# A change to a kernel

A Trainium2 kernel in Tile for eight cores. Each change is traced through the code before it is run; then its result is given, and at the end why.

## The inputs

From the reference program:

~~~python
kernel_name = 'mk_xattn_ffn_d1_seqx_r8_38d9ca'
~~~

The reference program's inputs, by name, type and shape, before any split over the cores:

~~~text
x: bfloat16 [8, 256, 256]
ctx_2048: bfloat16 [8, 1601, 256]
L0_xattn_W_fc: bfloat16 [256, 256]
L0_xattn_b_fc: bfloat16 [256]
L0_xattn_W_q: bfloat16 [256, 256]
L0_xattn_b_q: bfloat16 [256]
L0_xattn_W_k: bfloat16 [256, 256]
L0_xattn_b_k: bfloat16 [256]
L0_xattn_W_v: bfloat16 [256, 256, 1, 1]
L0_xattn_b_v: bfloat16 [256]
L0_ffn_gate_w: bfloat16 [256, 8]
L0_ffn_base_gate_up: bfloat16 [256, 1024]
L0_ffn_base_down: bfloat16 [512, 256]
L0_ffn_expert_gate_up: bfloat16 [8, 256, 1024]
L0_ffn_expert_down: bfloat16 [8, 512, 256]
~~~

## The kernel

This version passes the check below.

~~~python
import concourse.tile as tile
from concourse import bass, mybir
from concourse.masks import make_identity
F32 = mybir.dt.float32
BF = mybir.dt.bfloat16
FH = mybir.dt.float16
I32 = mybir.dt.int32
ACT = mybir.ActivationFunctionType
OP = mybir.AluOpType
AX = mybir.AxisListType
P = 128
NK = 1601
NT = 13
NP = NT * P
CH = [(0, 3), (3, 7), (7, 11), (11, 13)]
NSUB = 384
H = 16
DG = 16
E = 8
MARGIN = 65.0
FLAGS = 2 * H * P
CORES = ("core_a", "core_b", "hbm")
def input_shard_spec():
    return {"x": (CORES, None, None), "ctx_2048": (CORES, None, None)}
def ktile(j):
    return (j * P, min(P, NK - j * P))
class Kern:
    def __init__(self, tc, ins, outs):
        self.tc, self.nc, self.ins, self.out = tc, tc.nc, ins, outs[0]
    def bank(self, shape, dt):
        return self.ps["m"].tile(shape, dt, name="m")
    def warm(self, n):
        nc = self.nc
        ps = self.bank([P, 512], F32)
        for _ in range(n):
            nc.tensor.matmul(ps[:], lhsT=self.z[:, 0:P], rhs=self.z[:], start=True, stop=True)
    def load(self):
        nc, ins, sb = self.nc, self.ins, self.const
        x, ctx = ins["x"], ins["ctx_2048"]
        row = lambda n: ins[n][:].rearrange("(o f) -> o f", o=1)
        def rows(n, eng, part=1):
            t = sb.tile([part, 256], BF, name=n)
            eng.dma_start(out=t[:], in_=row(n) if part == 1 else row(n).broadcast_to([part, 256]))
            return t
        def wt(n):
            w = sb.tile([P, 2, 256], BF, name=n)
            src = ins["L0_xattn_" + n]
            nc.sync.dma_start_transpose(out=w[:], in_=src[:, :, 0, 0] if n == "W_v" else src[:, :])
            return w
        self.x = sb.tile([P, 2, 256], BF, name="x_sb")
        nc.scalar.dma_start(out=self.x[:], in_=x[0].rearrange("(t p) f -> p t f", p=P))
        self.bfr = rows("L0_xattn_b_fc", nc.gpsimd)
        self.bkr = rows("L0_xattn_b_k", nc.scalar)
        self.bqr = rows("L0_xattn_b_q", nc.scalar)
        self.cT = [sb.tile([P, 2, 512], BF, name=f"cT{a}") for a in range(4)]
        def cload(a):
            j0, j1 = CH[a]
            n = min(j1 * P, NK - 1) - j0 * P
            nc.sync.dma_start_transpose(out=self.cT[a][:, :, 0:n], in_=ctx[0, j0 * P : j0 * P + n, :])
        self.wfT = wt("W_fc")
        cload(0)
        self.wk0 = wt("W_k")
        cload(1)
        self.wq0 = wt("W_q")
        cload(2)
        cload(3)
        self.wvT = wt("W_v")
        last = NK - 1 - CH[3][0] * P
        with nc.allow_non_contiguous_dma(reason="one key row"):
            nc.scalar.dma_start(out=self.cT[3][:, :, last], in_=ctx[0, NK - 1, :].rearrange("(c p) -> p c", p=P))
        self.bfb = sb.tile([P, 256], BF, name="bfb")
        nc.sync.dma_start(out=self.bfb[:], in_=row("L0_xattn_b_fc").broadcast_to([P, 256]))
        self.bvb = rows("L0_xattn_b_v", nc.sync, P)
        self.gw = sb.tile([64, 4, E], BF, name="gw")
        nc.sync.dma_start(out=self.gw[:], in_=ins["L0_ffn_gate_w"][:, :].rearrange("(c p) e -> p c e", p=64))
        self.wgu, self.wd = [], []
        for e in range(E + 1):
            gu = ins["L0_ffn_base_gate_up"][:, :] if e == 0 else ins["L0_ffn_expert_gate_up"][e - 1]
            dn = ins["L0_ffn_base_down"][:, :] if e == 0 else ins["L0_ffn_expert_down"][e - 1]
            a = sb.tile([P, 4, 512], BF, name=f"wgu{e}")
            for half in range(2):
                nc.sync.dma_start(out=a[64 * half : 64 * half + 64], in_=gu[:, 512 * half : 512 * half + 512].rearrange("(c p) f -> p c f", p=64))
            b = sb.tile([P, 4, 256], BF, name=f"wd{e}")
            nc.sync.dma_start(out=b[:], in_=dn.rearrange("(c p) f -> p c f", p=P))
            self.wgu.append(a)
            self.wd.append(b)
    def consts(self):
        nc, sb = self.nc, self.const
        self.idb = sb.tile([P, P], BF, name="idb")
        make_identity(nc, self.idb[:])
        self.idh = sb.tile([P, P], FH, name="idh")
        nc.gpsimd.tensor_copy(out=self.idh[:], in_=self.idb[:])
        self.onec = sb.tile([P, 1], BF, name="onec")
        nc.gpsimd.memset(self.onec[:], 1.0)
        self.one = sb.tile([1, 1], BF, name="one")
        nc.vector.memset(self.one[:], 1.0)
        self.wqT = sb.tile([P, 2, H, 32], BF, name="wqT")
        self.wkT = sb.tile([P, 2, H, 32], BF, name="wkT")
        self.bpad = sb.tile([1, 2, H, 32], BF, name="bpad")
        nc.vector.memzero(self.bpad[:])
        nc.vector.memset(self.bpad[:, 0, :, 16:17], 1.0)
        self.pm = sb.tile([P, 2], F32, name="pm")
        nc.vector.memset(self.pm[:], 0.0)
        for j in range(4):
            nc.vector.memset(self.pm[32 * j : 32 * j + 32, j % 2 : j % 2 + 1], 0.25)
        nc.vector.memzero(self.wkT[:])
        nc.vector.memzero(self.wqT[:])
    def consts2(self):
        nc, sb = self.nc, self.const
        self.kT = [sb.tile([P, NP], FH, name=f"kT{g}") for g in range(4)]
        for g in range(4):
            nc.gpsimd.memset(self.kT[g][:, NK:NP], 0.0)
        self.Mp = sb.tile([P, 2, 4, 320], FH, name="Mp")
        nc.gpsimd.memzero(self.Mp[:])
        self.V = [sb.tile([P, H, 17], FH, name=f"V{j}") for j in range(NT)]
        nc.gpsimd.memset(self.V[NT - 1][:], 0.0)
        for j in range(NT):
            n = min(P, NK - j * P)
            nc.gpsimd.memset(self.V[j][:n, :, 16:17], 1.0)
    def pad(self, src, dst):
        self.nc.gpsimd.tensor_copy(out=dst[:].rearrange("p c h d -> p (c h) d")[:, :, 0:16], in_=src[:].rearrange("p c (h d) -> p (c h) d", d=16))
    def biasfc(self):
        nc, sb = self.nc, self.const
        self.bc = sb.tile([P, 10], F32, name="bc")
        ps = self.bank([P, 2], F32)
        for oc in range(2):
            nc.tensor.matmul(ps[:, oc : oc + 1], lhsT=self.bfr[:, oc * P : (oc + 1) * P], rhs=self.one[:], start=True, stop=True)
        nc.scalar.copy(self.bc[:, 8:10], ps[:])
    def biaskq(self):
        nc, sb = self.nc, self.const
        ps = self.bank([P, 8], F32)
        for k in range(2):
            for g in range(4):
                nc.tensor.matmul(ps[:, k * 4 + g : k * 4 + g + 1], lhsT=self.bpad[:, k, g * 4 : g * 4 + 4, :].rearrange("p h d -> p (h d)"), rhs=self.one[:], start=True, stop=True)
        nc.scalar.copy(self.bc[:, 0:8], ps[:])
        self.bq2 = sb.tile([P, 4], F32, name="bq2")
        nc.vector.tensor_scalar(out=self.bq2[:], in0=self.bc[:, 4:8], scalar1=self.pm[:, 1:2], scalar2=None, op0=OP.mult)
    def norm(self, srcs, outs, nm):
        nc, sb = self.nc, self.small
        n = range(len(srcs))
        mv = [sb.tile([P, 2], F32, name=f"{nm}{k}mv") for k in n]
        y = [sb.tile([P, 1], F32, name=f"{nm}{k}y") for k in n]
        t = [sb.tile([P, 1], F32, name=f"{nm}{k}t") for k in n]
        for k in n:
            nc.vector.bn_aggr(out=mv[k][:], in_=srcs[k])
        v = [mv[k][:, 1:2] for k in n]
        for k in n:
            nc.vector.tensor_scalar(out=v[k], in0=v[k], scalar1=1e-5, scalar2=256.0, op0=OP.add, op1=OP.mult)
        for k in n:
            nc.vector.tensor_scalar(out=y[k][:].bitcast(I32), in0=v[k].bitcast(I32), scalar1=-0.5, scalar2=1597463007.0, op0=OP.mult, op1=OP.add)
        for c in (3.0, 12.0):
            for k in n:
                nc.vector.scalar_tensor_tensor(out=t[k][:], in0=y[k][:], scalar=v[k], in1=y[k][:], op0=OP.mult, op1=OP.mult)
            for k in n:
                nc.vector.scalar_tensor_tensor(out=y[k][:], in0=t[k][:], scalar=c, in1=y[k][:], op0=OP.subtract, op1=OP.mult)
        for k in n:
            src, out = outs[k]
            nc.vector.tensor_scalar(out=out, in0=src, scalar1=mv[k][:, 0:1], scalar2=y[k][:, 0:1], op0=OP.subtract, op1=OP.mult)
    def norm1(self):
        nc = self.nc
        self.r = self.const.tile([P, 2, 256], FH, name="r")
        st = [self.small.tile([P, 6], F32, name=f"l1{t}st") for t in range(2)]
        for t in range(2):
            nc.vector.bn_stats(out=st[t][:], in_=self.x[:, t, :])
        self.norm([st[t][:] for t in range(2)], [(self.x[:, t, :], self.r[:, t, :]) for t in range(2)], "l1")
    def rtrans(self):
        nc = self.nc
        ps = self.bank([P, 2, 256], FH)
        for c in range(2):
            for t in range(2):
                nc.tensor.transpose(ps[:, c, t * P : (t + 1) * P], self.r[:, t, c * P : (c + 1) * P], self.idh[:])
        self.rT = self.const.tile([P, 2, 256], FH, name="rT")
        nc.vector.tensor_copy(out=self.rT[:], in_=ps[:])
    def refs(self):
        nc = self.nc
        self.refT = self.const.tile([P, 2, 256], FH, name="refT")
        for oc in range(2):
            ps = self.bank([P, 256], F32)
            for ic in range(2):
                nc.tensor.matmul(ps[:], lhsT=self.wfT[:, ic, oc * P : (oc + 1) * P], rhs=self.rT[:, ic, :], start=ic == 0, stop=ic == 1)
            self.relu("av"[oc], self.refT[:, oc, :], ps[:], oc)
    def relu(self, eng, out, in_, oc):
        nc = self.nc
        if eng == "a":
            nc.scalar.activation(out, in_, ACT.Relu, bias=self.bc[:, 8 + oc : 9 + oc])
        else:
            nc.vector.tensor_scalar(out=out, in0=in_, scalar1=self.bc[:, 8 + oc : 9 + oc], scalar2=0.0, op0=OP.add, op1=OP.max)
    def qgroup(self, g):
        nc = self.nc
        ps = self.bank([P, 256], F32)
        for c in range(2):
            nc.tensor.matmul(ps[:], lhsT=self.wqT[:, c, g * 4 : g * 4 + 4, :].rearrange("p h d -> p (h d)"), rhs=self.refT[:, c, :], start=c == 0, stop=c == 1)
        q = self.const.tile([P, 2, 2, P], FH, name=f"q0{g}")
        src = ps[:].rearrange("p (t q) -> p t q", t=2)
        nc.vector.tensor_scalar(out=q[:, :, 0, :], in0=src, scalar1=self.bc[:, 4 + g : 5 + g], scalar2=self.pm[:, 0:1], op0=OP.add, op1=OP.mult)
        nc.scalar.activation(q[:, :, 1, :], src, ACT.Identity, bias=self.bq2[:, g : g + 1], scale=self.pm[:, 1:2])
        self.q0.append(q)
    def residual(self, t):
        nc, sb = self.nc, self.const
        ps = self.bank([P, 256], F32)
        for c in range(2):
            nc.tensor.matmul(ps[:], lhsT=self.rT[:, c, t * P : (t + 1) * P], rhs=self.wfT[:, c, :], start=c == 0, stop=c == 1)
        xb = sb.tile([P, 256], F32, name=f"xb{t}")
        nc.gpsimd.tensor_add(out=xb[:], in0=self.x[:, t, :], in1=self.bvb[:])
        xr = sb.tile([P, 256], F32, name=f"xr{t}")
        nc.vector.tensor_add(out=xr[:], in0=ps[:], in1=self.bfb[:])
        nc.vector.scalar_tensor_tensor(out=xr[:], in0=xr[:], scalar=0.0, in1=xb[:], op0=OP.max, op1=OP.add)
        self.xr[t] = xr
    def sup(self, a, engs="av"):
        nc = self.nc
        j0, j1 = CH[a]
        n = min(j1 * P, NK) - j0 * P
        sT = self.const.tile([P, 2, 512], FH, name=f"supT{a}")
        ps = self.ps["aff"].tile([P, 2, 512], F32, name="aff")
        for oc in range(2):
            for ic in range(2):
                nc.tensor.matmul(ps[:, oc, :n], lhsT=self.wfT[:, ic, oc * P : (oc + 1) * P], rhs=self.cT[a][:, ic, :n], start=ic == 0, stop=ic == 1)
        for oc in range(2):
            self.relu(engs[oc], sT[:, oc, :n], ps[:, oc, :n], oc)
        self.supT.append(sT)
    def kgroup(self, a, g, act=False):
        nc = self.nc
        j0, j1 = CH[a]
        k0, n = j0 * P, min(j1 * P, NK) - j0 * P
        ps = self.bank([P, 512], F32)
        for c in range(2):
            nc.tensor.matmul(ps[:, :n], lhsT=self.wkT[:, c, g * 4 : g * 4 + 4, :].rearrange("p h d -> p (h d)"), rhs=self.supT[a][:, c, :n], start=c == 0, stop=c == 1)
        if act:
            nc.scalar.activation(self.kT[g][:, k0 : k0 + n], ps[:, :n], ACT.Identity, bias=self.bc[:, g : g + 1])
        else:
            nc.vector.tensor_scalar(out=self.kT[g][:, k0 : k0 + n], in0=ps[:, :n], scalar1=self.bc[:, g : g + 1], scalar2=None, op0=OP.add)
    def values(self, j):
        nc = self.nc
        ps = self.bank([P, 2, 256], F32)
        js = range(j, min(j + 2, NT))
        for jj in js:
            w = min(P, NK - jj * P)
            a = next(a for a in range(4) if CH[a][0] <= jj < CH[a][1])
            for c in range(2):
                nc.tensor.matmul(ps[:w, jj - j, :], lhsT=self.supT[a][:, c, (jj - CH[a][0]) * P : (jj - CH[a][0]) * P + w], rhs=self.wvT[:, c, :], start=c == 0, stop=c == 1)
        for jj in js:
            w = min(P, NK - jj * P)
            nc.vector.tensor_copy(out=self.V[jj][:w, :, 0:16], in_=ps[:w, jj - j, :].rearrange("p (h d) -> p h d", d=16))
    def maxima(self, t, g, b):
        nc = self.nc
        if b == 0:
            self.nm[t, g] = self.small.tile([P, 2, 2], F32, name="nm", bufs=4)
        nm = self.nm[t, g]
        pr = [self.bank([P, 512], F32) for r in range(2)]
        for r in range(2):
            s = slice(64 * r, 64 * r + 64)
            nc.tensor.matmul(pr[r][:, :NSUB], lhsT=self.q0[g][s, t, b, :], rhs=self.kT[g][s, :NSUB], start=True, stop=True)
        for r in range(2):
            nc.vector.tensor_reduce(out=nm[:, b, r : r + 1], in_=pr[r][:, :NSUB], axis=AX.X, op=OP.max, negate=True)
        if b == 1:
            self.setshift(t, g, MARGIN)
    def setshift(self, t, g, margin):
        self.nc.vector.tensor_scalar(out=self.Mp[:, t, g, :].rearrange("p (b x) -> p b x", b=2)[:, :, 16:128:64], in0=self.nm[t, g][:], scalar1=-margin, scalar2=None, op0=OP.add)
    def shift(self, t, g):
        nc = self.nc
        ps = self.bank([P, 2, P], FH)
        for b in range(2):
            nc.tensor.transpose(ps[:, b, :], self.Mp[:, t, g, b * P : (b + 1) * P], self.idh[:])
        qb = self.const.tile([P, 2, P], FH, name=f"qb{t}{g}")
        nc.vector.tensor_add(out=qb[:], in0=ps[:], in1=self.q0[g][:, t, :, :])
        self.qb[t, g] = qb
    def unit(self, t, g, j0):
        nc = self.nc
        if j0 == 0:
            self.pt[t, g] = self.work.tile([P, NT, 4, P], BF, name="pt", bufs=4)
        pt, qb = self.pt[t, g], self.qb[t, g]
        nj = min(2, NT - j0)
        ps = self.ps["aff"].tile([P, 2, 2, 256], F32, name="aff")
        for j in range(j0, j0 + nj):
            for r in range(2):
                s = slice(64 * r, 64 * r + 64)
                nc.tensor.matmul(ps[:, r, j - j0, :], lhsT=self.kT[g][s, j * P : (j + 1) * P], rhs=qb[s].rearrange("p b q -> p (b q)"), start=True, stop=True)
        nc.scalar.activation(pt[:, j0 : j0 + nj].rearrange("p k (r b) q -> p r k (b q)", r=2), ps[:, :, :nj, :], ACT.Exp)
    def weigh(self, t, g, part):
        nc = self.nc
        pt = self.pt[t, g]
        if part == 0:
            self.acc = [self.bank([P, 4, 17], F32) for r in range(2)]
        for j in range(0, 7) if part == 0 else range(7, NT):
            for h in range(4):
                for r in range(2):
                    s = slice(64 * r, 64 * r + 64)
                    nc.tensor.matmul(self.acc[r][:, h, :], lhsT=pt[s, j, h, :], rhs=self.V[j][s, g * 4 + h, :], start=(j == 0 and h == 0), stop=(j == NT - 1), skip_group_check=True)
    def attn(self, t, g):
        nc, acc = self.nc, self.acc
        rec = self.small.tile([P, 4], F32, name="rec", bufs=4)
        at = self.small.tile([P, 4, 17], F32, name="at", bufs=2)
        nc.vector.tensor_copy(out=at[:], in_=acc[0][:])
        nc.vector.tensor_add(out=at[:], in0=at[:], in1=acc[1][:])
        nc.gpsimd.tensor_copy(out=self.S[:, t, g * 4 : g * 4 + 4], in_=at[:, :, 16])
        nc.vector.reciprocal(out=rec[:], in_=at[:, :, 16])
        nc.vector.tensor_mul(out=at[:, :, 0:16], in0=at[:, :, 0:16], in1=rec[:].unsqueeze(2).to_broadcast([P, 4, 16]))
        nc.vector.tensor_add(out=self.x1[t][:, g * 64 : (g + 1) * 64].rearrange("p (h d) -> p h d", d=16), in0=at[:, :, 0:16], in1=self.xr[t][:, g * 64 : (g + 1) * 64].rearrange("p (h d) -> p h d", d=16))
        if g == 0:
            self.st[t] = self.small.tile([P, 4, 6], F32, name=f"l2{t}st")
        nc.vector.bn_stats(out=self.st[t][:, g, :], in_=self.x1[t][:, g * 64 : (g + 1) * 64])
    def norm2(self, t):
        nc = self.nc
        h = self.work.tile([P, 4, 2, 64], FH, name="h", bufs=2)
        self.norm([self.st[t][:]], [(self.x1[t][:].rearrange("p (c k) -> p c k", c=4).unsqueeze(2).to_broadcast([P, 4, 2, 64]), h[:])], f"l2{t}")
        self.h[t] = h
    def check(self):
        nc, sb = self.nc, self.small
        ok = sb.tile([P, 2 * H], F32, name="ok")
        ok2 = sb.tile([P, 2 * H], F32, name="ok2")
        cb = sb.tile([P, 2 * H], BF, name="cb")
        s = self.S[:].rearrange("p t h -> p (t h)")
        nc.gpsimd.tensor_single_scalar(out=ok[:], in_=s, scalar=1e-30, op=OP.is_gt)
        nc.gpsimd.tensor_single_scalar(out=ok2[:], in_=s, scalar=1e33, op=OP.is_lt)
        nc.gpsimd.tensor_mul(out=cb[:], in0=ok[:], in1=ok2[:])
        ps = self.bank([1, 2 * H], F32)
        nc.tensor.matmul(ps[:], lhsT=self.onec[:], rhs=cb[:], start=True, stop=True)
        tot = sb.tile([1, 1], F32, name="tot")
        nc.vector.tensor_reduce(out=tot[:], in_=ps[:], axis=AX.X, op=OP.add)
        self.good = sb.tile([1, 1], I32, name="good")
        nc.gpsimd.tensor_copy(out=self.good[:], in_=tot[:])
    def redo(self):
        nc = self.nc
        for t in range(2):
            for g in range(4):
                part = self.small.tile([P, 4, 4], F32, name="part", bufs=2)
                nm = self.small.tile([P, 2, 2], F32, name="nm", bufs=4)
                for b in range(2):
                    for a in range(4):
                        k0, n = CH[a][0] * P, min(CH[a][1] * P, NK) - CH[a][0] * P
                        for r in range(2):
                            s = slice(64 * r, 64 * r + 64)
                            ps = self.bank([P, 512], F32)
                            nc.tensor.matmul(ps[:, :n], lhsT=self.q0[g][s, t, b, :], rhs=self.kT[g][s, k0 : k0 + n], start=True, stop=True)
                            nc.vector.tensor_reduce(out=part[:, 2 * b + r, a : a + 1], in_=ps[:, :n], axis=AX.X, op=OP.max)
                nc.vector.tensor_reduce(out=nm[:].rearrange("p b r -> p (b r)"), in_=part[:], axis=AX.X, op=OP.max, negate=True)
                self.nm[t, g] = nm
                self.setshift(t, g, 0.0)
                self.shift(t, g)
                for j in range(0, NT, 2):
                    self.unit(t, g, j)
                self.weigh(t, g, 0)
                self.weigh(t, g, 1)
                self.attn(t, g)
            self.norm2(t)
            self.htrans(t)
            for f in self.ffn(t):
                f()
    def htrans(self, t):
        nc, h = self.nc, self.h[t]
        ps = self.bank([P, 4, P], FH)
        for c in range(4):
            nc.tensor.transpose(ps[:, c, :], h[:, c].rearrange("p a k -> p (a k)"), self.idh[:])
        hT = self.work.tile([P, 4, P], FH, name="hT", bufs=2)
        nc.vector.tensor_copy(out=hT[:], in_=ps[:])
        self.hT[t] = hT
    def logits(self, t):
        nc = self.nc
        ps = self.bank([P, E], F32)
        for c in range(4):
            nc.tensor.matmul(ps[:], lhsT=self.hT[t][0:64, c, :], rhs=self.gw[:, c, :], start=c == 0, stop=c == 3)
        self.lg[t] = self.small.tile([P, E], F32, name=f"lg{t}")
        nc.vector.tensor_copy(out=self.lg[t][:], in_=ps[:])
    def route(self, t):
        nc, sb, lg = self.nc, self.small, self.lg[t]
        m8 = sb.tile([P, 8], F32, name=f"m8{t}")
        nc.vector.max(out=m8[:], in_=lg[:])
        c = 0.5 if t == 0 else 1.0
        d = sb.tile([P, 1], F32, name=f"d{t}")
        nc.vector.tensor_sub(out=d[:], in0=m8[:, 0:1], in1=m8[:, 1:2])
        nc.scalar.activation(d[:], d[:], ACT.Tanh, scale=0.5)
        w = sb.tile([P, 2], F32, name=f"w{t}")
        nc.vector.tensor_scalar(out=w[:, 0:1], in0=d[:], scalar1=c, scalar2=None, op0=OP.mult)
        nc.vector.tensor_scalar(out=w[:, 1:2], in0=d[:], scalar1=-0.5 * c, scalar2=0.5 * c, op0=OP.mult, op1=OP.add)
        cm = sb.tile([P, E], F32, name=f"cm{t}")
        c1 = sb.tile([P, E], F32, name=f"c1{t}")
        nc.vector.tensor_scalar(out=c1[:], in0=lg[:], scalar1=m8[:, 0:1], scalar2=w[:, 0:1], op0=OP.is_ge, op1=OP.mult)
        nc.vector.tensor_scalar(out=cm[:], in0=lg[:], scalar1=m8[:, 1:2], scalar2=w[:, 1:2], op0=OP.is_ge, op1=OP.mult)
        nc.vector.tensor_add(out=cm[:], in0=cm[:], in1=c1[:])
        self.cm[t] = cm
    def gateup(self, t, e, part):
        nc = self.nc
        if part == 0:
            if t == 1:
                pp = self.ps["aff"].tile([P, 2, 4, P], F32, name="aff")
                self.pr[t, e] = (pp[:, 0], pp[:, 1])
            else:
                self.pr[t, e] = (self.bank([P, 4, P], F32)[:], self.bank([P, 4, P], F32)[:])
        pr, hT = self.pr[t, e], self.hT[t]
        for i in (2 * part, 2 * part + 1):
            for c in range(4):
                for r in range(2):
                    s = slice(64 * r, 64 * r + 64)
                    nc.tensor.matmul(pr[r][:, i, :], lhsT=self.wgu[e][s, c, i * P : (i + 1) * P], rhs=hT[s, c, :], start=c == 0, stop=c == 3)
    def silu(self, t, e):
        nc = self.nc
        gp, up = self.pr[t, e]
        th = self.work.tile([P, 4, P], FH, name="th", bufs=3)
        us = self.work.tile([P, 4, P], BF, name="us", bufs=3)
        ac = self.work.tile([P, 4, P], BF, name="ac", bufs=3)
        self.ac[t, e] = ac
        if t == 1:
            nc.scalar.activation(us[:], gp, ACT.Silu)
            nc.vector.tensor_mul(out=ac[:], in0=us[:], in1=up)
            return
        a = self.work.tile([P, 4, P], BF, name="a", bufs=3)
        nc.scalar.activation(th[:], gp, ACT.Tanh, scale=0.5)
        if e == E:
            nc.scalar.copy(us[:], up)
        else:
            nc.vector.tensor_copy(out=us[:], in_=up)
        nc.vector.scalar_tensor_tensor(out=a[:], in0=th[:], scalar=1.0, in1=gp, op0=OP.add, op1=OP.mult)
        nc.gpsimd.tensor_mul(out=ac[:], in0=a[:], in1=us[:])
    def down(self, t, e):
        nc = self.nc
        if t == 0 or e == E:
            self.y = [self.bank([P, 256], F32)]
            for i in range(4):
                nc.tensor.matmul(self.y[0][:], lhsT=self.ac[t, e][:, i, :], rhs=self.wd[e][:, i, :], start=i == 0, stop=i == 3)
            return
        self.y = y = [self.bank([P, 256], F32) for r in range(2)]
        for i in range(4):
            for r in range(2):
                s = slice(64 * r, 64 * r + 64)
                nc.tensor.matmul(y[r][:], lhsT=self.ac[t, e][s, i, :], rhs=self.wd[e][s, i, :], start=i == 0, stop=i == 3)
    def add(self, t, e):
        nc, y = self.nc, self.y
        sc = (0.5 if t == 0 else 1.0) if e == 0 else self.cm[t][:, e - 1 : e]
        x1, z = self.x1[t][:], self.zt[:]
        last = self.o[:, t, :] if e == E else x1
        if t == 1 and e == E:
            nc.gpsimd.tensor_add(out=x1, in0=x1, in1=z)
        nc.vector.scalar_tensor_tensor(out=last, in0=y[0][:], scalar=sc, in1=x1, op0=OP.mult, op1=OP.add)
        if t == 0 or e == E:
            return
        if e == 0:
            nc.scalar.copy(z, y[1][:])
        else:
            yt = self.work.tile([P, 256], F32, name="yt", bufs=2)
            nc.scalar.activation(yt[:], y[1][:], ACT.Copy, scale=sc)
            nc.gpsimd.tensor_add(out=z, in0=z, in1=yt[:])
    def ffn(self, t):
        L = [lambda: (self.logits(t), self.gateup(t, 0, 0)), lambda: (self.gateup(t, 0, 1), self.silu(t, 0), self.route(t))]
        for e in range(1, E + 1):
            L.append(lambda e=e: self.gateup(t, e, 0))
            L.append(lambda e=e: (self.gateup(t, e, 1), self.silu(t, e)))
            L.append(lambda e=e: (self.down(t, e - 1), self.add(t, e - 1)))
        L.append(lambda: (self.down(t, E), self.add(t, E)))
        return L
    def run(self):
        tc, nc = self.tc, self.nc
        from contextlib import ExitStack
        ET = mybir.EngineType
        with ExitStack() as es:
            self.const = es.enter_context(tc.sbuf_pool(name="const", bufs=1))
            self.work = es.enter_context(tc.sbuf_pool(name="work", bufs=2))
            self.small = es.enter_context(tc.sbuf_pool(name="small", bufs=2))
            self.ps = {n: es.enter_context(tc.psum_pool(name=n, bufs=b)) for n, b in (("aff", 2), ("m", 4))}
            sb = self.const
            self.load()
            with tc.manual_schedule(engines={ET.PE, ET.Activation}):
                rest = self.compute()
            with tc.manual_schedule(engines={ET.PE, ET.Activation, ET.DVE}):
                self.tail(*rest)
            good = nc.values_load(self.good[0:1, 0:1], min_val=0, max_val=2 * H * P, skip_runtime_bounds_check_because="a count of 2 * H * P flags")
            with tc.If(good < FLAGS, preferred_fallthrough_block=False):
                self.redo()
            every = self.work.tile([P, NT, 4, P], BF, name="pt", bufs=4)[:].rearrange("p a b c -> p (a b c)")[:, 0:4096].rearrange("p (r f) -> p r f", r=8)
            with tc.collective(replica_groups=[list(range(8))], shared_outs=[every], sems=1) as cc:
                (recv,) = cc.sems
                cc.remote_dma_broadcast_einops(every, self.o[:].rearrange("p t f -> p (t f)"), remote_sem=recv, repeat="R p f -> S p R f")
                cc.wait_inc(recv, 16, acquire=[every])
            nc.sync.dma_start(out=self.out[:, :, :].rearrange("r (t p) f -> p r t f", p=P), in_=every.rearrange("p r (t f) -> p r t f", t=2))
    def compute(self):
        nc, sb = self.nc, self.const
        self.S = sb.tile([P, 2, H], F32, name="S")
        self.x1 = [sb.tile([P, 256], F32, name=f"x1{t}") for t in range(2)]
        self.o = sb.tile([P, 2, 256], BF, name="o")
        self.zt = sb.tile([P, 256], F32, name="zt")
        self.supT, self.q0 = [], []
        for n in ("qb", "pt", "hT", "h", "cm", "ac", "xr", "pr", "lg", "nm", "st"):
            setattr(self, n, {})
        self.z = sb.tile([P, 512], BF, name="zeros")
        nc.vector.memset(self.z[:], 0.0)
        nc.scalar.activation(sb.tile([P, 1], BF, name="first")[:], self.z[:, 0:1], ACT.Exp)
        self.warm(8)
        self.consts()
        for k, r in ((0, self.bkr), (1, self.bqr)):
            nc.gpsimd.tensor_copy(out=self.bpad[:, k, :, 0:16], in_=r[:].rearrange("p (h d) -> p h d", d=16))
        self.pad(self.wk0, self.wkT)
        self.pad(self.wq0, self.wqT)
        self.consts2()
        self.norm1()
        self.biasfc()
        self.sup(0, "aa")
        self.biaskq()
        self.warm(1)
        self.rtrans()
        self.kgroup(0, 0, True)
        self.warm(1)
        self.refs()
        self.sup(1, "av")
        self.qgroup(0)
        self.kgroup(1, 0, True)
        self.maxima(0, 0, 0)
        self.sup(2, "aa")
        self.maxima(0, 0, 1)
        self.kgroup(2, 0, True)
        self.sup(3, "aa")
        self.kgroup(0, 1, True)
        self.kgroup(3, 0, True)
        self.shift(0, 0)
        self.unit(0, 0, 0)
        self.unit(0, 0, 2)
        self.qgroup(1)
        self.unit(0, 0, 4)
        self.maxima(0, 1, 0)
        self.kgroup(1, 1)
        units = [(t, g, j) for t in range(2) for g in range(4) for j in range(0, NT, 2)]
        K = lambda a, g: lambda: self.kgroup(a, g, a in (1, 2))
        Q = lambda g: lambda: self.qgroup(g)
        MX = lambda t, g, b: lambda: self.maxima(t, g, b)
        SH = lambda t, g: lambda: self.shift(t, g)
        V = lambda j: lambda: self.values(j)
        RS = lambda t: lambda: self.residual(t)
        WA = lambda t, g: lambda: self.weigh(t, g, 0)
        WB = lambda t, g: lambda: (self.weigh(t, g, 1), self.attn(t, g))
        N2 = lambda: self.norm2(0)
        HT = lambda: self.htrans(0)
        WM = lambda n: lambda: self.warm(n)
        f0, f1 = self.ffn(0), self.ffn(1)
        side = {
            3: [MX(0, 1, 1), V(0)], 4: [V(2)], 5: [SH(0, 1), V(4)], 6: [K(0, 2)], 7: [Q(2)], 8: [MX(0, 2, 0), K(2, 1)], 9: [MX(0, 2, 1), V(6)], 10: [K(3, 1)],
            11: [K(1, 2)], 12: [SH(0, 2), V(8)], 13: [K(0, 3)], 14: [Q(3), K(2, 2)], 15: [MX(0, 3, 0), V(10)], 16: [MX(0, 3, 1), K(3, 2)], 17: [V(12), RS(0)], 18: [WA(0, 0)],
            19: [SH(0, 3), WB(0, 0)], 20: [K(1, 3)], 21: [WA(0, 1)], 22: [WB(0, 1), K(2, 3)], 23: [MX(1, 0, 0)], 24: [MX(1, 0, 1), K(3, 3)], 25: [WA(0, 2)], 26: [SH(1, 0), WB(0, 2)],
            27: [MX(1, 1, 0)], 28: [WA(0, 3)], 29: [WB(0, 3), N2], 30: [MX(1, 1, 1)], 31: [RS(1), WM(1)], 32: [SH(1, 1), WM(1)], 33: [WM(1)], 34: [WM(1)], 35: [HT, WM(1)],
            36: [MX(1, 2, 0)], 37: [MX(1, 2, 1)], 40: [SH(1, 2)],
        }
        T = lambda c, *fs: [(c, f) for f in fs]
        F = [(0.75 if i > 1 and i % 3 == 1 else 0.55, f) for i, f in enumerate(f0)]
        WW = lambda g: T(0.65, WA(1, g)) + T(0.6, WB(1, g))
        late = F[:5] + WW(0) + F[5:8] + T(0.35, MX(1, 3, 0)) + T(0.35, MX(1, 3, 1)) + F[8:11] + T(0.3, SH(1, 3)) + WW(1) + F[11:17] + WW(2) + F[17:23] + T(0.65, WA(1, 3))
        total = sum(c for c, _ in late)
        k, spent = 0, 0.0
        for u in range(3, len(units)):
            self.unit(*units[u])
            for f in side.get(u, []):
                f()
            if u >= 36:
                while k < len(late) and spent + late[k][0] / 2 < total * (u - 35) / 19.4:
                    spent += late[k][0]
                    late[k][1]()
                    k += 1
        return f0, f1
    def tail(self, f0, f1):
        self.weigh(1, 3, 1)
        self.attn(1, 3)
        self.norm2(1)
        f0[23]()
        f0[24]()
        self.down(0, E - 1)
        self.warm(3)
        self.htrans(1)
        self.add(0, E - 1)
        f1[0]()
        f1[1]()
        f0[26]()
        for i, f in enumerate(f1[2:]):
            if i == 6:
                self.check()
            f()
def kernel(tc, ins, outs):
    Kern(tc, ins, outs).run()
~~~

## The check

Each version is built for the chip and then run in the instruction-level simulator with its race detector on. The run must end, and the outputs must be finite and agree with the reference within bounds. A version can fail by a data race, a semaphore race, a deadlock, NaN or inf, wrong values, a read of memory that it has not written, or a refusal by the build. The simulator fills memory that was never written with NaN and refuses most reads of bytes that still belong to an earlier tile. Tile gives a tile its slot at its first write; tiles of one tag take their slots in the order in which the code first writes them, while other ready work may be reordered; a deadlock over slots is found when the kernel is built.

## Change 1, to the kernel above

~~~diff
--- before.py
+++ after.py
@@ -17,7 +17,7 @@
 H = 16
 DG = 16
 E = 8
-MARGIN = 65.0
+MARGIN = 75.0
 FLAGS = 2 * H * P
 CORES = ("core_a", "core_b", "hbm")
 def input_shard_spec():
@@ -60,8 +60,8 @@
         self.wfT = wt("W_fc")
         cload(0)
         self.wk0 = wt("W_k")
+        self.wq0 = wt("W_q")
         cload(1)
-        self.wq0 = wt("W_q")
         cload(2)
         cload(3)
         self.wvT = wt("W_v")
@@ -112,11 +112,12 @@
             nc.gpsimd.memset(self.kT[g][:, NK:NP], 0.0)
         self.Mp = sb.tile([P, 2, 4, 320], FH, name="Mp")
         nc.gpsimd.memzero(self.Mp[:])
-        self.V = [sb.tile([P, H, 17], FH, name=f"V{j}") for j in range(NT)]
-        nc.gpsimd.memset(self.V[NT - 1][:], 0.0)
-        for j in range(NT):
-            n = min(P, NK - j * P)
-            nc.gpsimd.memset(self.V[j][:n, :, 16:17], 1.0)
+        self.V2 = [sb.tile([P, 2, H, 17], FH, name=f"V{j}") for j in range((NT + 1) // 2)]
+        self.V = [self.V2[j // 2][:, j % 2] for j in range(NT)]
+        nc.gpsimd.memset(self.V[NT - 1], 0.0)
+        nc.gpsimd.memset(self.V[NT - 1][: NK - (NT - 1) * P, :, 16:17], 1.0)
+        for v in self.V2[:-1]:
+            nc.gpsimd.memset(v[:, :, :, 16:17], 1.0)
     def pad(self, src, dst):
         self.nc.gpsimd.tensor_copy(out=dst[:].rearrange("p c h d -> p (c h) d")[:, :, 0:16], in_=src[:].rearrange("p c (h d) -> p (c h) d", d=16))
     def biasfc(self):
@@ -192,6 +193,13 @@
             nc.tensor.matmul(ps[:], lhsT=self.wqT[:, c, g * 4 : g * 4 + 4, :].rearrange("p h d -> p (h d)"), rhs=self.refT[:, c, :], start=c == 0, stop=c == 1)
         q = self.const.tile([P, 2, 2, P], FH, name=f"q0{g}")
         src = ps[:].rearrange("p (t q) -> p t q", t=2)
+        if g > 1:
+            raw = self.work.tile([P, 2, P], FH, name="raw", bufs=2)
+            nc.scalar.activation(raw[:], src, ACT.Identity, bias=self.bc[:, 4 + g : 5 + g])
+            for b in range(2):
+                nc.gpsimd.tensor_scalar(out=q[:, :, b, :], in0=raw[:], scalar1=self.pm[:, b : b + 1], scalar2=None, op0=OP.mult)
+            self.q0.append(q)
+            return
         nc.vector.tensor_scalar(out=q[:, :, 0, :], in0=src, scalar1=self.bc[:, 4 + g : 5 + g], scalar2=self.pm[:, 0:1], op0=OP.add, op1=OP.mult)
         nc.scalar.activation(q[:, :, 1, :], src, ACT.Identity, bias=self.bq2[:, g : g + 1], scale=self.pm[:, 1:2])
         self.q0.append(q)
@@ -204,9 +212,9 @@
         nc.gpsimd.tensor_add(out=xb[:], in0=self.x[:, t, :], in1=self.bvb[:])
         xr = sb.tile([P, 256], F32, name=f"xr{t}")
         nc.vector.tensor_add(out=xr[:], in0=ps[:], in1=self.bfb[:])
-        nc.vector.scalar_tensor_tensor(out=xr[:], in0=xr[:], scalar=0.0, in1=xb[:], op0=OP.max, op1=OP.add)
+        nc.gpsimd.scalar_tensor_tensor(out=xr[:], in0=xr[:], scalar=0.0, in1=xb[:], op0=OP.max, op1=OP.add)
         self.xr[t] = xr
-    def sup(self, a, engs="av"):
+    def sup(self, a, engs="av", mid=None):
         nc = self.nc
         j0, j1 = CH[a]
         n = min(j1 * P, NK) - j0 * P
@@ -217,6 +225,8 @@
                 nc.tensor.matmul(ps[:, oc, :n], lhsT=self.wfT[:, ic, oc * P : (oc + 1) * P], rhs=self.cT[a][:, ic, :n], start=ic == 0, stop=ic == 1)
         for oc in range(2):
             self.relu(engs[oc], sT[:, oc, :n], ps[:, oc, :n], oc)
+            if mid and oc == 0:
+                mid()
         self.supT.append(sT)
     def kgroup(self, a, g, act=False):
         nc = self.nc
@@ -238,9 +248,9 @@
             a = next(a for a in range(4) if CH[a][0] <= jj < CH[a][1])
             for c in range(2):
                 nc.tensor.matmul(ps[:w, jj - j, :], lhsT=self.supT[a][:, c, (jj - CH[a][0]) * P : (jj - CH[a][0]) * P + w], rhs=self.wvT[:, c, :], start=c == 0, stop=c == 1)
-        for jj in js:
-            w = min(P, NK - jj * P)
-            nc.vector.tensor_copy(out=self.V[jj][:w, :, 0:16], in_=ps[:w, jj - j, :].rearrange("p (h d) -> p h d", d=16))
+        n = len(js)
+        w = min(P, NK - (j + n - 1) * P)
+        nc.vector.tensor_copy(out=self.V2[j // 2][:w, 0:n, :, 0:16], in_=ps[:w, 0:n, :].rearrange("p j (h d) -> p j h d", d=16))
     def maxima(self, t, g, b):
         nc = self.nc
         if b == 0:
@@ -294,8 +304,9 @@
         nc.vector.tensor_add(out=at[:], in0=at[:], in1=acc[1][:])
         nc.gpsimd.tensor_copy(out=self.S[:, t, g * 4 : g * 4 + 4], in_=at[:, :, 16])
         nc.vector.reciprocal(out=rec[:], in_=at[:, :, 16])
-        nc.vector.tensor_mul(out=at[:, :, 0:16], in0=at[:, :, 0:16], in1=rec[:].unsqueeze(2).to_broadcast([P, 4, 16]))
-        nc.vector.tensor_add(out=self.x1[t][:, g * 64 : (g + 1) * 64].rearrange("p (h d) -> p h d", d=16), in0=at[:, :, 0:16], in1=self.xr[t][:, g * 64 : (g + 1) * 64].rearrange("p (h d) -> p h d", d=16))
+        eng = nc.gpsimd if g < 3 and t == 0 else nc.vector
+        eng.tensor_mul(out=at[:, :, 0:16], in0=at[:, :, 0:16], in1=rec[:].unsqueeze(2).to_broadcast([P, 4, 16]))
+        eng.tensor_add(out=self.x1[t][:, g * 64 : (g + 1) * 64].rearrange("p (h d) -> p h d", d=16), in0=at[:, :, 0:16], in1=self.xr[t][:, g * 64 : (g + 1) * 64].rearrange("p (h d) -> p h d", d=16))
         if g == 0:
             self.st[t] = self.small.tile([P, 4, 6], F32, name=f"l2{t}st")
         nc.vector.bn_stats(out=self.st[t][:, g, :], in_=self.x1[t][:, g * 64 : (g + 1) * 64])
@@ -310,7 +321,7 @@
         ok2 = sb.tile([P, 2 * H], F32, name="ok2")
         cb = sb.tile([P, 2 * H], BF, name="cb")
         s = self.S[:].rearrange("p t h -> p (t h)")
-        nc.gpsimd.tensor_single_scalar(out=ok[:], in_=s, scalar=1e-30, op=OP.is_gt)
+        nc.gpsimd.tensor_single_scalar(out=ok[:], in_=s, scalar=1e-34, op=OP.is_gt)
         nc.gpsimd.tensor_single_scalar(out=ok2[:], in_=s, scalar=1e33, op=OP.is_lt)
         nc.gpsimd.tensor_mul(out=cb[:], in0=ok[:], in1=ok2[:])
         ps = self.bank([1, 2 * H], F32)
@@ -493,31 +504,25 @@
         self.norm1()
         self.biasfc()
         self.sup(0, "aa")
+        self.rtrans()
         self.biaskq()
-        self.warm(1)
-        self.rtrans()
         self.kgroup(0, 0, True)
-        self.warm(1)
         self.refs()
-        self.sup(1, "av")
-        self.qgroup(0)
+        self.sup(1, "aa", lambda: self.qgroup(0))
+        self.maxima(0, 0, 0)
+        self.maxima(0, 0, 1)
         self.kgroup(1, 0, True)
-        self.maxima(0, 0, 0)
         self.sup(2, "aa")
-        self.maxima(0, 0, 1)
-        self.kgroup(2, 0, True)
-        self.sup(3, "aa")
-        self.kgroup(0, 1, True)
-        self.kgroup(3, 0, True)
         self.shift(0, 0)
         self.unit(0, 0, 0)
+        self.kgroup(2, 0)
         self.unit(0, 0, 2)
-        self.qgroup(1)
+        self.sup(3, "vv")
         self.unit(0, 0, 4)
-        self.maxima(0, 1, 0)
-        self.kgroup(1, 1)
+        self.kgroup(3, 0)
+        self.kgroup(0, 1)
         units = [(t, g, j) for t in range(2) for g in range(4) for j in range(0, NT, 2)]
-        K = lambda a, g: lambda: self.kgroup(a, g, a in (1, 2))
+        K = lambda a, g: lambda: self.kgroup(a, g, a == 1)
         Q = lambda g: lambda: self.qgroup(g)
         MX = lambda t, g, b: lambda: self.maxima(t, g, b)
         SH = lambda t, g: lambda: self.shift(t, g)
@@ -530,10 +535,10 @@
         WM = lambda n: lambda: self.warm(n)
         f0, f1 = self.ffn(0), self.ffn(1)
         side = {
-            3: [MX(0, 1, 1), V(0)], 4: [V(2)], 5: [SH(0, 1), V(4)], 6: [K(0, 2)], 7: [Q(2)], 8: [MX(0, 2, 0), K(2, 1)], 9: [MX(0, 2, 1), V(6)], 10: [K(3, 1)],
-            11: [K(1, 2)], 12: [SH(0, 2), V(8)], 13: [K(0, 3)], 14: [Q(3), K(2, 2)], 15: [MX(0, 3, 0), V(10)], 16: [MX(0, 3, 1), K(3, 2)], 17: [V(12), RS(0)], 18: [WA(0, 0)],
-            19: [SH(0, 3), WB(0, 0)], 20: [K(1, 3)], 21: [WA(0, 1)], 22: [WB(0, 1), K(2, 3)], 23: [MX(1, 0, 0)], 24: [MX(1, 0, 1), K(3, 3)], 25: [WA(0, 2)], 26: [SH(1, 0), WB(0, 2)],
-            27: [MX(1, 1, 0)], 28: [WA(0, 3)], 29: [WB(0, 3), N2], 30: [MX(1, 1, 1)], 31: [RS(1), WM(1)], 32: [SH(1, 1), WM(1)], 33: [WM(1)], 34: [WM(1)], 35: [HT, WM(1)],
+            3: [Q(1)], 4: [MX(0, 1, 0), MX(0, 1, 1)], 5: [K(1, 1)], 6: [SH(0, 1), V(0)], 7: [K(0, 2)], 8: [Q(2), K(2, 1)], 9: [V(2)], 10: [MX(0, 2, 0), K(3, 1)],
+            11: [MX(0, 2, 1), K(1, 2)], 12: [V(4)], 13: [SH(0, 2), K(0, 3)], 14: [Q(3)], 15: [K(2, 2), V(6)], 16: [MX(0, 3, 0), V(8)], 17: [MX(0, 3, 1), K(3, 2)], 18: [V(10), V(12)],
+            19: [K(1, 3)], 20: [SH(0, 3), RS(0), WA(0, 0)], 21: [WB(0, 0)], 22: [K(2, 3), WA(0, 1)], 23: [WB(0, 1), MX(1, 0, 0)], 24: [K(3, 3)], 25: [MX(1, 0, 1), WA(0, 2)], 26: [WB(0, 2)],
+            27: [SH(1, 0), MX(1, 1, 0)], 28: [WA(0, 3)], 29: [WB(0, 3), N2], 30: [MX(1, 1, 1)], 31: [RS(1), WM(1)], 32: [SH(1, 1), WM(1)], 33: [WM(1)], 34: [WM(1)], 35: [HT, WM(1)],
             36: [MX(1, 2, 0)], 37: [MX(1, 2, 1)], 40: [SH(1, 2)],
         }
         T = lambda c, *fs: [(c, f) for f in fs]
~~~

### Trace

1. Hunks in order.
- `MARGIN` 65 to 75: the shift written to `Mp`.
- `wq0` transpose DMA moves ahead of `cload(1)`, on the same sync queue.
- 13 `V{j}` tiles become 7 `V2` tiles `[P, 2, H, 17]`, with `V[j]` as slices.
- `qgroup` for g > 1: new tag `raw` (work, 2 slots), an ACT evacuation, two Pool `tensor_scalar`.
- `residual`: the last op goes to Pool.
- `sup`: gains a `mid` callback.
- `values`: one copy per pair of key tiles.
- `attn`: two ops on Pool for t = 0, g < 3.
- `check`: lower bound becomes 1e-34.
- Prologue and `side` reordered; two `warm(1)` dropped; `K` uses ACT only for a == 1.

2. Margin. Does a normal row still pass the flag? The subset maximum gives one key about e^-75 = 2.7e-33, so the sum is at least that, above 1e-34. fp16 rounding of a shift near 100 moves it by a few percent. The reciprocal is at most about 4e32, finite in fp32. bf16 `pt` has a normal floor near 1.2e-38 = e^-87.3, so keys more than about 12 below the subset maximum fall under it, each with relative weight under 5e-6. The upper bound 1e33 now admits a true maximum 10 further up, still far from overflow. Rows outside go to `redo` with margin 0.0. Values hold.

3. W_q order. `pad(self.wq0, self.wqT)` waits on its own DMA through Tile. Both neighbours are transposes on the one SP stream, so no second transposing stream appears.

4. `V2` layout. Tile 6 holds j = 12 in half 0; half 1 is never written. Is it read? `weigh` runs j to 12 only, and `values(12)` has n = 1, so it writes `[:65, 0:1]`. Nothing touches half 1. For j = 12, all 128 rows are zeroed, then rows 0 to 64 of column 16 become 1, then 65 rows of columns 0:16 are copied. `weigh` with r = 1 reads rows 64:128, all written. For tiles 0 to 5, `v[:, :, :, 16:17]` sets both halves' ones and `values` fills 0:16.

5. `values` trips. j = 0: n = 2, w = min(128, 1601 - 128) = 128. j = 10: w = min(128, 1601 - 1408) = 128. j = 12: w = 1601 - 1536 = 65. Source `[w, n, 16, 16]` matches the destination; both matmul groups lie in one 2048-byte bank and the second opens after the first is complete. The copy follows both, by Tile's dependencies.

6. `qgroup` for g = 2, 3. ACT reads PSUM and writes `raw` in SBUF; Pool then reads only SBUF `raw` and `pm`. Does the algebra match? Old half 1 was src*pm + bq*pm; new is (src + bq)*pm, with pm 0 or 0.25, exact apart from the fp16 rounding of `raw`. Shapes are `[P, 2, 128]` on both sides. Row 16 stays 0, so `shift` still supplies it alone. Two calls fill two slots, so no reuse wait arises. `bq2` is not needed there; append order is qgroup 0 (inside `sup(1)`), then 1 (u = 3), 2 (u = 8), 3 (u = 14), which matches the indices.

7. Pool operands. The Trainium skill says GPSIMD cannot touch PSUM. `residual`: `xr` and `xb` are SBUF, and the op that reads `ps` stays on VectorE. `attn`: `at`, `rec`, `x1`, `xr` are SBUF; `acc` is read by vector ops only. Is a Pool `scalar_tensor_tensor` with max and add accepted? The Trainium skill does not list it either way; the operands meet the printed memory rules. Each Pool op stays within its partitions, so no core reads another core's rows. The following vector `bn_stats` gets its wait from Tile.

8. Space. Const in bytes: loads 71232; identities, ones, padded weights, `pm` 6752; `kT` 13312; `Mp` 5120; V 7616; bias 96; r/rT/refT 3072; q0 4096; xb/xr 4096; supT 8192; qb 4096; S 128; x1 2048; o/zt/zeros/first 3104. That is 132960. Work: pt 53248, h and hT 4096, th/us/ac/a 12288, yt 2048, raw 1024, giving 72704. Small: norm tiles 896, l2 stats 384, nm/rec/part 384, at 576, check tiles 768, lg 128, route 640, giving 3776. The sum is 209440 against about 208 KiB: about 3,400 bytes spare.

9. Prologue reads. `rtrans` needs `r` and `idh`, both earlier. `refs` needs `bc[:, 8:10]` from `biasfc`; `qgroup(0)` needs `bc`, `bq2` (`biaskq`) and `refT`, all earlier. In `sup(1)`, the callback sits between two ACT relus; its ACT op depends on PE matmuls over `wqT` and `refT`, not on the second relu, so no loop of waits forms. `maxima(0,0,*)` needs `kT[0][:, :384]`, written by `kgroup(0,0)`, chunk 0 being 3*128 = 384. Units 0, 2, 4 reach key 768, inside chunk 1 (384 to 896). Unit u = 3 reaches 1024, from `kgroup(2,0)`; u = 5 reaches 1536, from `kgroup(3,0)`. Both precede the loop.

10. `side`, run by hand.
- g = 1: first unit u = 7, `SH(0,1)` at 6, maxima at 4 after `Q(1)` at 3; K(1) at 5 for u = 8; K(2) at 8 for u = 10; K(3) at 10 for u = 12.
- g = 2: u = 14, `SH` at 13, maxima 10 and 11, `Q` 8, K(0) 7; K(1) 11 for u = 15; K(2) 15 for 17; K(3) 17 for 19.
- g = 3: u = 21, `SH` at 20, maxima 16 and 17, `Q` 14, K(0) 13; K(1) 19 for 22; K(2) 22 for 24; K(3) 24 for 26.
- t = 1: (1,0) starts at u = 28 with `SH(1,0)` at 27, maxima 23 and 25; (1,1) at 35 with `SH` at 32.

Each side list follows its own unit, and equality never occurs. V(12) at 18 precedes `WA(0,0)` at 20; `RS(0)` at 20 precedes `WB(0,0)` at 21, so `self.xr[0]` exists.

11. Slots. `pt` has 4: the fifth, at u = 28, needs (0,0), last read at 21; u = 35 needs (0,1), read at 23; u = 42 needs (0,2), read at 26. `m` has 4: `acc` holds two from `WA` to `WB`, with only units (tag `aff`) between each pair up to 29, so PE is not starved. `MX(0,1,0), MX(0,1,1)` at u = 4 take two each and free them by DVE reduces that depend on earlier PE work. `sup(3, "vv")` frees its `aff` by DVE relus, which wait on nothing later.

12. Tail order on DVE: for t = 1 `attn` still uses vector, so the manual DVE order there keeps its contents. In `redo`, t = 0 with g < 3 goes to Pool on the same SBUF tiles, ordered by Tile.

13. Weighing. No step ends in a fault. The riskiest new access is the half-written last `V2` tile, closed by `range(7, NT)` in `weigh` with `V[NT - 1]` wholly zeroed; the remaining doubt is Pool's acceptance of `scalar_tensor_tensor`. The version is expected to pass.

Verdict before the run: it passes the check (chance of passing: 83 in 100).

### Result

The version was refused by the build.

~~~text
ValueError: I-680: Engine Pool is invalid for TensorScalarPtr instruction. Must be DVE. A scalar_tensor_tensor runs only on the Vector engine (DVE), and the compiler refuses the program. Use nc.vector.scalar_tensor_tensor
~~~

## Trying a fix

I-680 says that engine Pool is invalid for a TensorScalarPtr instruction, and names the form: a scalar_tensor_tensor runs only on DVE. Change 1 set this off in `residual`, by turning the op that folds `xr` and `xb` from `nc.vector` to `nc.gpsimd`. Step 7 asked about it and left it open; both operands being in SBUF does not settle which engine has the op. The other printed calls of that name, in `norm`, `silu` and `add`, are on `nc.vector`. A repair has to compute max(xr, 0) + xb without that op on Pool. Returning the line to `nc.vector` would do, but gives up the move. A Pool `tensor_single_scalar` with `OP.max`, then a Pool `tensor_add`, keeps it in forms that `check` and `residual` already use on Pool.

~~~diff
--- before.py
+++ after.py
@@ -213,5 +213,6 @@
         xr = sb.tile([P, 256], F32, name=f"xr{t}")
         nc.vector.tensor_add(out=xr[:], in0=ps[:], in1=self.bfb[:])
-        nc.gpsimd.scalar_tensor_tensor(out=xr[:], in0=xr[:], scalar=0.0, in1=xb[:], op0=OP.max, op1=OP.add)
+        nc.gpsimd.tensor_single_scalar(out=xr[:], in_=xr[:], scalar=0.0, op=OP.max)
+        nc.gpsimd.tensor_add(out=xr[:], in0=xr[:], in1=xb[:])
         self.xr[t] = xr
     def sup(self, a, engs="av", mid=None):
~~~

No scalar_tensor_tensor remains on Pool. The two ops give the same fp32 result in place, each element staying in its partition, and add no tile, so the about 3,400 spare bytes stand. Tile orders them after the vector add and before `attn`. The remaining risk is a fault that the refusal hid: the Pool `tensor_scalar` with a pointer scalar in `qgroup`, the broadcast multiply on Pool, or a slot wait in the reordered prologue. None is visible in the code, so a pass is likely. Chance of passing: 85 in 100.

The patched version passed the check.

The run confirms that the check accepts the split on Pool, and that the refusal hid no second fault that the check reports; the patched version was not run on a chip. The patch cures the fault: the refused instruction is gone, and the move to Pool stays. It gives up the single instruction for two, the second waiting for the first. No other printed line needs the same mend. The pass does not prove the other hunks one by one.

## Why change 1 failed

An instruction has to be one that its engine accepts, whatever memories its operands lie in. For `scalar_tensor_tensor` that engine is the Vector engine alone, and the rule comes from the build's message. Before the change, the engine name `nc.vector` in `residual` was the whole protection of this line.

On a chip. The build refuses this version, so no program exists and nothing reaches a chip.

The trace in hindsight. Step 7 went wrong. It stopped at the right line and asked "Is a Pool `scalar_tensor_tensor` with max and add accepted?", then left the engine unsettled and rested on "the operands meet the printed memory rules". Legal memory for an operand was allowed to stand for legality of the instruction on that engine. Step 13 repeated the doubt yet forecast a pass.

The printed kernel gave a warning. Every `scalar_tensor_tensor` in it runs on `nc.vector`, while `tensor_add`, `tensor_mul`, `tensor_copy` and `tensor_single_scalar` all occur on `nc.gpsimd`. The Pool form was therefore a new use with no precedent. That shows an unverified instruction; the prohibition itself is printed in the message. The same precedents pointed to the two forms that the patched version uses.

Step 11 holds: between each `WA` and its `WB`, at 20 and 21, 22 and 23, 25 and 26, 28 and 29, only a unit stands.

To carry over. When a change moves an instruction to another engine, check that the engine accepts that instruction as well as its operands' memories; a `scalar_tensor_tensor` belongs on the Vector engine only, and on Pool it has to be split into forms that Pool accepts.
